# A change to a kernel

A Trainium2 kernel in Tile for eight cores. Each change is traced through the code before it is run; then its result is given, and at the end why.

## The inputs

From the reference program:

~~~python
kernel_name = 'mk_adj_preln_d4_adj_r2_ac5eaf'
~~~

The reference program's inputs, by name, type and shape, before any split over the cores:

~~~text
x: bfloat16 [128, 128, 128]
adj: bfloat16 [128, 128]
L0_gnn_Wg0: bfloat16 [128, 128]
L0_gnn_bg0: bfloat16 [128]
L0_gnn_Wg1: bfloat16 [128, 128]
L0_gnn_bg1: bfloat16 [128]
L0_gnn_Wih: bfloat16 [4, 512, 128]
L0_gnn_Whh: bfloat16 [4, 512, 128]
L0_gnn_bih: bfloat16 [4, 512]
L0_gnn_bhh: bfloat16 [4, 512]
L1_gnn_W1: bfloat16 [128, 128]
L1_gnn_b1: bfloat16 [128]
L1_gnn_W2: bfloat16 [128, 128]
L1_gnn_b2: bfloat16 [128]
L2_gnn_W1: bfloat16 [256, 128]
L2_gnn_b1: bfloat16 [256]
L2_gnn_g1: bfloat16 [256]
L2_gnn_be1: bfloat16 [256]
L2_gnn_W2: bfloat16 [128, 256]
L2_gnn_b2: bfloat16 [128]
L2_gnn_g2: bfloat16 [128]
L2_gnn_be2: bfloat16 [128]
L3_gnn_W1: bfloat16 [128, 256]
L3_gnn_W2: bfloat16 [256, 512]
L3_gnn_W3: bfloat16 [512, 128]
~~~

## The kernel

This version passes the check below. Parts that the changes do not touch are left out, as marked.

~~~python
import numpy as np
from concourse import mybir
F32=mybir.dt.float32; BF16=mybir.dt.bfloat16; I32=mybir.dt.int32
A=mybir.AluOpType; AF=mybir.ActivationFunctionType; AX=mybir.AxisListType
N=128
SC=4.0
F=64
J=16
LAG=2
SHAPES={"cols":([N,64],F32),"lam":([N,F],F32),"SG":([N,64],F32),"e":([N,N+1],F32),"IE":([N,2,N],F32),"BM":([N,2,N],F32),
    "PH":([N,16,2,18],F32),"ST":([N,2,8,2],F32),"Ncf":([N,F],F32),"Nc":([N,F+1],BF16),"iotab":([N,N],BF16),
    "Xn":([N,64],F32),"RS":([N,64],F32),"half":([N,8],F32),
    "lf_W0":([1,2,16],F32),"lf_W1":([1,2,16],F32),"lf_TH":([1,2,16],F32),"lf_FL":([1,1],F32)}
class Eig:
    def __init__(s, tc, pool, psum, adj):
        nc=s.nc=tc.nc; s.tc=tc; s.pool=pool; s.psum=psum
        s.held={}
        def T(n,sh=[N,N],d=F32):
            if n in s.held: return s.held[n]
            t=s.pool.tile(sh,d,name=n)
            return t
        s.T=T
        s.I=T("I"); s.shift=T("shift"); s.iota=T("iota"); s.pts=T("pts",[N,F])
        s.adjb=T("adjb",[N,N],BF16)
        nc.sync.dma_start(s.adjb[:],adj[:,:])
        pl=nc.gpsimd; v=nc.vector
        s.fz=T("fz",[N,512],BF16); v.memset(s.fz[:],0.0)
        rel=T("rel"); fl=dict(allow_small_or_imprecise_dtypes=True)
        pl.iota(rel[:],[[1,N]],base=0,channel_multiplier=-1,**fl)
        v.tensor_scalar(s.I[:],rel[:],0.0,None,A.is_equal)
        s.Ib=T("Ib",[N,N],BF16); v.tensor_scalar(s.Ib[:],rel[:],0.0,None,A.is_equal)
        pl.iota(s.pts[:],[[1,F]],base=0,channel_multiplier=F,**fl)
        pl.iota(s.iota[:],[[1,N]],base=0,channel_multiplier=0,**fl)
        s.pix=T("pix",[N,2]); pl.iota(s.pix[:],[[0,2]],base=0,channel_multiplier=1,**fl)
        v.tensor_scalar(s.shift[:],rel[:],1.0,None,A.is_equal)
    def filler(s,n):
        ft=s.P('fil')
        for a in n: s.mm(ft[:,0:a],s.Ib[:],s.fz[:,0:a])
    def hold(s,names):
        for n in names:
            sh,d=SHAPES.get(n,([N,N],F32)); s.held[n]=s.pool.tile(sh,d,name=n)
    def P(s,tag,n=N):
        return s.psum.tile([N,512],F32,name=tag,tag=tag)
    def mm(s,out,l,r,start=True,stop=True): s.nc.tensor.matmul(out,l,r,start=start,stop=stop)
    def bc(s,ap): return ap.broadcast_to([N,N])
    def setup(s):
        nc=s.nc; v=nc.vector; T=s.T
        s.a=T("a"); v.tensor_copy(s.a[:],s.adjb[:])
        s.filler([512]*9)
        pt=s.P("psA"); nc.tensor.transpose(pt[:,0:N],s.a[:],s.I[:])
        s.filler([512]*5)
        s.at=T("at"); v.tensor_copy(s.at[:],pt[:,0:N])
        c=s.c=T("cols",[N,64]); v.memset(c[:],0.0)
        v.reduce_sum(c[:,0:1],s.a[:],axis=AX.X); v.reduce_sum(c[:,1:2],s.at[:],axis=AX.X)
        jk=s.jk=T("jk")
        v.scalar_tensor_tensor(jk[:],s.a[:],1.0,s.I[:],A.mult,A.mult,accum_out=c[:,2:3])
        deg=c[:,3:4]
        v.tensor_tensor(deg,c[:,0:1],c[:,1:2],A.add); v.tensor_tensor(deg,deg,c[:,2:3],A.subtract)
        v.tensor_scalar(c[:,4:5],deg,1e-30,None,A.max)
        nc.scalar.activation(c[:,5:6],c[:,4:5],AF.Sqrt)
        v.reciprocal(c[:,6:7],c[:,5:6])
        v.tensor_tensor(c[:,9:10],c[:,6:7],c[:,6:7],A.mult); v.tensor_scalar(c[:,9:10],c[:,9:10],c[:,4:5],-0.5,A.mult,A.mult)
        v.scalar_tensor_tensor(c[:,6:7],c[:,9:10],1.5,c[:,6:7],A.add,A.mult)
        v.tensor_scalar(c[:,7:8],deg,0.0,None,A.is_gt)
        di=c[:,8:9]; v.tensor_tensor(di,c[:,6:7],c[:,7:8],A.mult)
        ps=s.P("psB"); s.mm(ps[:,0:N],s.bc(di),s.I[:])
        t=T("As");
        v.tensor_tensor(t[:],s.a[:],s.at[:],A.add)
        v.tensor_scalar(jk[:],s.I[:],deg,2.0,A.mult,A.mult)
        v.tensor_tensor(t[:],jk[:],t[:],A.subtract)
        v.tensor_scalar(t[:],t[:],di,0.5*SC,A.mult,A.mult)
        v.tensor_tensor(t[:],t[:],ps[:,0:N],A.mult)
        v.scalar_tensor_tensor(t[:],s.I[:],-SC,t[:],A.mult,A.add)
        s.As=t
        v.tensor_reduce(c[:,10:11],t[:],AX.X,A.add,apply_absolute_value=True)
        v.scalar_tensor_tensor(jk[:],t[:],1.0,s.I[:],A.mult,A.mult,accum_out=c[:,11:12])
        v.tensor_reduce(c[:,12:13],c[:,11:12],AX.X,A.add,apply_absolute_value=True)
        v.tensor_tensor(c[:,12:13],c[:,10:11],c[:,12:13],A.subtract)
        v.tensor_tensor(c[:,13:14],c[:,11:12],c[:,12:13],A.add)
        v.tensor_tensor(c[:,14:15],c[:,11:12],c[:,12:13],A.subtract)
        ps=s.P("psC"); s.mm(ps[:,0:N],s.bc(c[:,13:14]),s.I[:]); s.mm(ps[:,N:2*N],s.bc(c[:,14:15]),s.I[:])
        v.tensor_reduce(c[:,15:16],ps[:,0:N],AX.X,A.max)
        v.tensor_reduce(c[:,16:17],ps[:,N:2*N],AX.X,A.min)
        v.tensor_tensor(c[:,17:18],c[:,15:16],c[:,16:17],A.subtract)
        v.tensor_scalar(c[:,18:19],c[:,17:18],1.002/(N*F),None,A.mult)
        s.h=c[:,18:19]
        v.tensor_scalar(c[:,19:20],c[:,17:18],-0.001,None,A.mult)
        v.tensor_tensor(c[:,20:21],c[:,16:17],c[:,19:20],A.add); s.lo=c[:,20:21]
        s.lam=T("lam",[N,F]); v.tensor_scalar(s.lam[:],s.pts[:],s.h,s.lo,A.mult,A.add)
    def lanczos(s, steps=N, sturm=True, burst=8, fill=((512,),(512,),(512,),(512,),(512,),(512,))):
        nc=s.nc; v=nc.vector; T=s.T; tc=s.tc; ac=nc.scalar; pl=nc.gpsimd
        X=s.X=T("X"); R=s.R=T("R"); N2=s.N2=T("N2"); ng=s.ng=T("gam"); e2=s.e2=T("e2"); s.ne2=T("ne2")
        BT=[T("BT"),T("BT2")]; jk=T("lsm",[N,64])
        An=T("An"); pl.tensor_scalar(An[:],s.As[:],-1.0,0.0,A.mult,A.add)
        v.tensor_copy(X[:,0:1],s.I[:,0:1]); v.tensor_copy(BT[0][:],s.As[:]); pl.tensor_copy(BT[1][:],s.As[:])
        Ib=s.Ib; fz=s.fz
        v.memset(e2[:,0:1],0.0)
        ft=s.P('fil')
        def filler(n):
            for a in n: s.mm(ft[:,0:a],Ib[:],fz[:,0:a])
        if sturm:
            p=[T("pst%d"%i,[N,F]) for i in range(3)]
            sgn=[T("sgn%d"%i,[N,9*F],BF16) for i in range(2)]
            pl.memset(sgn[0][:,0:F],1.0)
            pl.memset(p[2][:],0.0); pl.memset(p[0][:],1.0)
            psc=T("psc",[N,F]); psc2=T("psc2",[N,F])
            v1=[T("v1%d"%i,[N,F]) for i in range(2)]; us=[T("u%d"%i,[N,F]) for i in range(2)]; prod=T("prod",[N,8*F],BF16)
            cnt=s.P("x5"); s.cntps=cnt
        def st_u(k):
            pk=p[k%3]
            if k%32==0 and k>0:
                pm=p[(k+2)%3]
                v.tensor_tensor(pm[:],pm[:],psc2[:],A.mult)
                v.tensor_tensor(pk[:],pk[:],psc2[:],A.mult)
            v.scalar_tensor_tensor(us[k%2][:],s.lam[:],ng[:,k:k+1],pk[:],A.add,A.mult)
            if k>0: ac.activation(v1[k%2][:],p[(k+2)%3][:],AF.Copy,scale=e2[:,k:k+1])
        def st_p(k):
            pk=p[k%3]; pn=p[(k+1)%3]; u=us[k%2]
            if k>0: v.tensor_tensor(pn[:],u[:],v1[k%2][:],A.subtract)
            else: v.tensor_copy(pn[:],u[:])
            ch=k//8; sl=k%8; sg=sgn[ch%2]; so=sgn[(ch+1)%2]
            ac.activation(sg[:,(sl+1)*F:(sl+2)*F],pn[:],AF.Sign)
            if sl==7:
                if k<N-1: ac.activation(so[:,0:F],pn[:],AF.Sign)
            m=k%32
            if m==28: v.scalar_tensor_tensor(psc[:],pn[:],-1.0,pn[:],A.mult,A.max)
            elif m==29: v.scalar_tensor_tensor(psc[:],pn[:],-1.0,psc[:],A.mult,A.max)
            elif m==30:
                v.tensor_tensor(psc[:],psc[:],pk[:],A.max)
                v.tensor_scalar(psc2[:].bitcast(I32),psc[:].bitcast(I32),0x7F800000,0x7F800000,A.bitwise_and,A.bitwise_xor)
        def st_c(k):
            ch=k//8; sg=sgn[ch%2]
            (v if ch==15 else pl).tensor_tensor(prod[:],sg[:,0:8*F],sg[:,F:9*F],A.mult)
        def st_m(k):
            ch=k//8
            for j in range(8): s.mm(cnt[:,0:F],Ib[:],prod[:,j*F:(j+1)*F],start=(ch==0 and j==0),stop=(ch==15 and j==7))
        pend=None
        with tc.manual_schedule(engines={mybir.EngineType.PE,mybir.EngineType.DVE}):
          for k in range(0,steps,2):
            x=X[:,k:k+1]; x1=X[:,k+1:k+2]; xp=X[:,k-1:k]; r=R[:,k:k+1]; r1=R[:,k+1:k+2]; rp=R[:,k-1:k]
            o=16*((k//2)%4); w=jk[:,o:o+1]; un=jk[:,o+1:o+2]; t=jk[:,o+2:o+3]; yr=jk[:,o+3:o+4]; yr1=jk[:,o+4:o+5]; tc0=jk[:,o+5:o+6]
            last=k==steps-2; resc=k%8==0 and k>0
            pw=s.P("psC"); s.mm(pw[:,0:1],BT[0][:],x)
            if k==0: filler([512]*burst)
            pn=s.P("n0"); s.mm(pn[:,0:1],s.bc(x),x)
            filler(fill[0])
            pa=s.P("psA"); s.mm(pa[:,0:1],An[:],x)
            if pend is not None:
                v.scalar_tensor_tensor(BT[1][:],pend[0],pend[1],BT[0][:],A.mult,A.add)
            v.reciprocal(r,pn[:,0:1])
            if k>0:
                c0=e2[:,k:k+1]
                if resc:
                    v.tensor_tensor(tc0,pn[:,0:1],rp,A.mult); v.tensor_tensor(tc0,tc0,N2[:,k-2:k-1],A.mult); c0=tc0
                    pl.tensor_tensor(e2[:,k:k+1],tc0,N2[:,k-2:k-1],A.mult)
                else: v.tensor_tensor(c0,pn[:,0:1],rp,A.mult)
                v.scalar_tensor_tensor(w,xp,c0,pw[:,0:1],A.mult,A.subtract)
            else: v.tensor_scalar(w,pw[:,0:1],-1.0,None,A.mult)
            if k%8==6: ac.copy(N2[:,k:k+1],pn[:,0:1])
            ac.activation(yr,pa[:,0:1],AF.Copy,scale=r)
            pd=s.P("psD"); s.mm(pd[:,0:1],s.bc(x),w)
            if not last: filler(fill[1])
            pv=s.P("n1"); s.mm(pv[:,0:1],BT[1][:],w)
            pb=s.P("psB"); nc.tensor.transpose(pb[:,0:N],x.broadcast_to([N,N]),s.I[:])
            filler(fill[2])
            if sturm and k>=2: st_u(k-2); st_p(k-2)
            v.tensor_tensor(ng[:,k:k+1],pd[:,0:1],r,A.mult)
            v.scalar_tensor_tensor(x1,x,ng[:,k:k+1],w,A.mult,A.subtract)
            v.scalar_tensor_tensor(un,w,ng[:,k:k+1],pv[:,0:1],A.mult,A.add)
            pn1=s.P("n0"); s.mm(pn1[:,0:1],s.bc(x1),x1)
            pd1=s.P("psD"); s.mm(pd1[:,0:1],s.bc(x1),un)
            filler(fill[3])
            if not last:
                v.scalar_tensor_tensor(BT[0][:],pb[:,0:N],yr,BT[1][:],A.mult,A.add)
                pa=s.P("psA"); s.mm(pa[:,0:1],An[:],x1)
                pb=s.P("psB"); nc.tensor.transpose(pb[:,0:N],x1.broadcast_to([N,N]),s.I[:])
            if sturm and k>=10 and k%8==2: st_m(k-3)
            else: filler(fill[4])
            v.tensor_tensor(e2[:,k+1:k+2],pn1[:,0:1],r,A.mult)
            v.reciprocal(r1,pn1[:,0:1])
            v.tensor_tensor(ng[:,k+1:k+2],pd1[:,0:1],r1,A.mult)
            if not last:
                v.scalar_tensor_tensor(t,x,e2[:,k+1:k+2],un,A.mult,A.add)
                x2=X[:,k+2:k+3]
                if k%8==6:
                    v.scalar_tensor_tensor(t,x1,ng[:,k+1:k+2],t,A.mult,A.subtract)
                    v.tensor_tensor(x2,t,r,A.mult)
                else: v.scalar_tensor_tensor(x2,x1,ng[:,k+1:k+2],t,A.mult,A.subtract)
                ac.activation(yr1,pa[:,0:1],AF.Copy,scale=r1)
                pend=(pb[:,0:N],yr1)
            if sturm and k>=2:
                st_u(k-1); st_p(k-1)
                if (k-1)%8==7: st_c(k-1)
          if sturm:
            for j in (2,1): st_u(steps-j); st_p(steps-j)
            st_c(steps-1); st_m(steps-1)
            s.neg(steps); s.vprep()
          else: s.neg(steps)
    def neg(s,steps): s.nc.vector.tensor_scalar(s.ne2[:,0:steps],s.e2[:,0:steps],-1.0,None,A.mult)
    def tracker(s,lo,hi):
        nc=s.nc; v=nc.vector; T=s.T
        G=T("G"); Xn=T("Xn",[N,64]); RS=T("RS",[N,64]); trk=T("trk",[N,16*8]); half=T("half",[N,8])
        if lo==0:
            v.tensor_copy(G[:],s.I[:]); nc.gpsimd.memset(s.SG[:],0.0); nc.gpsimd.memset(half[:],0.5); v.memset(s.SG[:,0:1],1.0)
        for b in range(lo,hi,8):
            nc.gpsimd.tensor_tensor(RS[:,b:b+8],s.R[:,b:b+8],half[:],A.pow)
            nc.gpsimd.tensor_tensor(Xn[:,b:b+8],s.X[:,b:b+8],RS[:,b:b+8],A.mult)
            for kk in range(max(b,1),b+8):
                s.track(kk,Xn,G,trk)
    def track(s,k,Xn,G,trk):
        nc=s.nc; v=nc.vector
        q=Xn[:,k:k+1]; m=N-k
        pg=s.P("x5"); s.mm(pg[:,0:m],s.bc(q),G[:,k:])
        t=trk[:,16*(k%8):16*(k%8)+16]; al=pg[:,0:1]
        v.tensor_scalar(t[:,0:1],s.SG[:,k-1:k],-2e-6,None,A.mult)
        v.tensor_scalar(t[:,1:2],al,t[:,0:1],2.0,A.is_ge,A.mult)
        v.tensor_scalar(t[:,2:3],t[:,1:2],-1.0,None,A.add)
        v.tensor_scalar(s.SG[:,k:k+1],t[:,2:3],-1.0,None,A.mult)
        v.tensor_scalar(t[:,3:4],al,t[:,2:3],1.0,A.mult,A.add)
        v.reciprocal(t[:,4:5],t[:,3:4])
        v.scalar_tensor_tensor(t[:,5:6],G[:,k:k+1],t[:,2:3],q,A.mult,A.add)
        v.tensor_scalar(t[:,6:7],t[:,5:6],t[:,4:5],-1.0,A.mult,A.mult)
        v.scalar_tensor_tensor(G[:,k+1:],pg[:,1:m],t[:,6:7],G[:,k+1:],A.mult,A.add)
    def counts(s):
        s.nc.vector.tensor_copy(s.T("Ncf",[N,F])[:],s.cntps[:,0:F])
    def bprep(s):
        nc=s.nc; v=nc.vector; T=s.T
        s.Nc=T("Nc",[N,F+1],BF16); v.tensor_copy(s.Nc[:,F:F+1],s.pix[:,0:1])
        s.iotab=T("iotab",[N,N],BF16); nc.gpsimd.tensor_copy(s.iotab[:],s.iota[:])
    def bins(s):
        nc=s.nc; v=nc.vector; T=s.T; c=s.c
        nf=T("Ncf",[N,F])
        v.tensor_scalar(s.Nc[:,0:F],nf[:],0.5,64.0,A.mult,A.add)
        last=c[:,22:23]; v.tensor_scalar(last,nf[:,F-1:F],0.5,64.0,A.mult,A.add)
        ps=s.P("psA"); s.mm(ps[:,0:1],s.shift[:],last)
        G2=T("bG2",[N,N],BF16); v.tensor_scalar(G2[:],s.iotab[:],last,None,A.is_lt)
        H=T("bH",[N,N],BF16)
        v.scalar_tensor_tensor(H[:],s.iotab[:],ps[:,0:1],G2[:],A.is_ge,A.mult)
        ps=s.P("psB"); s.mm(ps[:,0:F+1],H[:],s.Nc[:])
        tmp=T("tmpF",[N,F])
        v.tensor_scalar(tmp[:],ps[:,0:F],s.pix[:,0:1],0.0,A.is_le,A.add,accum_out=c[:,31:32])
# ... lines 242 to 244 left out
    def vprep(s):
        nc=s.nc; v=nc.vector; T=s.T
        e=s.e=T("e",[N,N+1]); v.memset(e[:,0:1],1.0); v.memset(e[:,N:N+1],1.0)
        nc.scalar.activation(e[:,1:N],s.ne2[:,1:N],AF.Sqrt,scale=-1.0)
        ie=T("ie",[N,N+1]); v.reciprocal(ie[:],e[:])
        s.IE=T("IE",[N,2,N]); s.BM=T("BM",[N,2,N])
        nc.gpsimd.tensor_copy(s.IE[:,0,:],ie[:,1:N+1]); nc.gpsimd.tensor_copy(s.IE[:,1,::-1],ie[:,0:N])
        v.tensor_tensor(s.BM[:,0,:],e[:,0:N],ie[:,1:N+1],A.mult); v.memset(s.BM[:,0,0:1],0.0)
        v.tensor_tensor(s.BM[:,1,::-1],e[:,1:N+1],ie[:,0:N],A.mult); v.memset(s.BM[:,1,0:1],0.0)
        S=s.S=8; L=s.L=16
        s.PH=T("PH",[N,2*S,2,L+2]); nc.gpsimd.memset(s.PH[:,:,:,0:2],0.0)
        nc.gpsimd.memset(s.PH[:,:,0,1:2],1.0); nc.gpsimd.memset(s.PH[:,:,1,0:1],1.0)
        s.ST=T("ST",[N,2,S,2]); nc.gpsimd.memset(s.ST[:],0.0); nc.gpsimd.memset(s.ST[:,:,0,0:1],1.0)
    def vecs(s):
        nc=s.nc; v=nc.vector; T=s.T; c=s.c; S=s.S; L=s.L; PH=s.PH; ST=s.ST; e=s.e
        D=T("D"); v.tensor_scalar(D[:],s.ng[:],s.l0,None,A.add)
        C=T("C",[N,2,N])
        v.tensor_tensor(C[:,0,:],D[:],s.IE[:,0,:],A.mult); v.tensor_tensor(C[:,1,:],D[:,::-1],s.IE[:,1,:],A.mult)
        Cv=C[:].rearrange("p d (s l) -> p (d s) l",l=L); Bv=s.BM[:].rearrange("p d (s l) -> p (d s) l",l=L)
        bc2=lambda ap: ap.unsqueeze(2).broadcast_to([N,2*S,2])
        t1=T("vt1",[N,2*S,2]); t2=[T("vt2%d"%i,[N,2*S,2]) for i in range(2)]
        for i in range(L):
# ... lines 267 to 269 left out
        M=T("vM",[N,2*S,2,2]); mx=T("vmx",[N,2*S]);
        v.tensor_reduce(mx[:],PH[:,:,:,L:L+2],AX.XY,A.max,apply_absolute_value=True)
        v.reciprocal(mx[:],mx[:])
        v.tensor_tensor(M[:],PH[:,:,:,L+1:L-1:-1],mx[:].unsqueeze(2).unsqueeze(3).broadcast_to([N,2*S,2,2]),A.mult)
        Mv=M[:].rearrange("p (d s) b c -> p d s b c",d=2)
        u1=T("vu1",[N,2,2]); u2=T("vu2",[N,2,2])
        for k in range(S-1):
            v.tensor_tensor(u1[:],Mv[:,:,k,0,:],ST[:,:,k,0:1].broadcast_to([N,2,2]),A.mult)
            v.tensor_tensor(u2[:],Mv[:,:,k,1,:],ST[:,:,k,1:2].broadcast_to([N,2,2]),A.mult)
            v.tensor_tensor(ST[:,:,k+1,:],u1[:],u2[:],A.add)
        STv=ST[:].rearrange("p d s c -> p (d s) c")
        w1=T("vw1",[N,2*S,L+1]); w2=T("vw2",[N,2*S,L+1])
        v.tensor_tensor(w1[:],PH[:,:,0,1:],STv[:,:,0:1].broadcast_to([N,2*S,L+1]),A.mult)
        nc.gpsimd.tensor_tensor(w2[:],PH[:,:,1,1:],STv[:,:,1:2].broadcast_to([N,2*S,L+1]),A.mult)
        v.tensor_tensor(w1[:],w1[:],w2[:],A.add)
        R=T("vR",[N,2,N]); Rv=R[:].rearrange("p d (s l) -> p (d s) l",l=L)
        v.reciprocal(Rv,w1[:,:,1:])
        v.tensor_tensor(Rv,w1[:,:,0:L],Rv,A.mult)
        v.memset(R[:,:,N-1:N],0.0)
# ... lines 289 to 301 left out
        v.scalar_tensor_tensor(g[:],g[:],1.0,oh[:],A.mult,A.mult,accum_out=c[:,32:33])
        nc.scalar.activation(c[:,26:27],c[:,25:26],AF.Sqrt); v.reciprocal(c[:,27:28],c[:,26:27])
        v.tensor_scalar(z[:],z[:],c[:,27:28],None,A.mult)
        s.lamz=c[:,35:36]
        v.tensor_tensor(c[:,34:35],c[:,27:28],c[:,27:28],A.mult); v.tensor_tensor(c[:,34:35],c[:,34:35],c[:,32:33],A.mult)
        v.tensor_tensor(s.lamz,s.l0,c[:,34:35],A.subtract)
        ps=s.P("psD"); s.mm(ps[:,0:N],s.bc(s.l0),s.I[:])
        s.lmx=T("lmx",[N,1]); v.tensor_reduce(s.lmx[:],ps[:,0:N],AX.X,A.max)
        xt=s.P("psA"); nc.tensor.transpose(xt[:,0:N],s.X[:],s.I[:])
        QT=s.QT=T("QT"); v.tensor_copy(QT[:],xt[:,0:N])
        v.scalar_tensor_tensor(g[:],QT[:],1.0,QT[:],A.mult,A.mult,accum_out=c[:,28:29])
        nc.scalar.activation(c[:,29:30],c[:,28:29],AF.Sqrt); v.reciprocal(c[:,30:31],c[:,29:30])
        v.tensor_scalar(QT[:],QT[:],c[:,30:31],None,A.mult)
        pz=s.P("psB"); nc.tensor.transpose(pz[:,0:N],z[:],s.I[:])
        ZT=T("ZT"); v.tensor_copy(ZT[:],pz[:,0:N])
        pu=s.P("psC"); pt=s.P("psD"); s.mm(pu[:,0:N],QT[:],ZT[:]); s.mm(pt[:,0:N],ZT[:],QT[:])
        s.U=T("U"); s.UT=T("UT"); nc.scalar.copy(s.U[:],pu[:,0:N]); nc.scalar.copy(s.UT[:],pt[:,0:N])
        s.gaps(s.lamz,0)
    def gaps(s,lam,it):
        nc=s.nc; v=nc.vector
        LR=s.LR=s.T("LR%d"%it); W=s.W=s.T("Wg%d"%it)
        pc=s.P("fil"); s.mm(pc[:,0:N],s.bc(lam),s.I[:])
        nc.scalar.copy(LR[:],pc[:,0:N])
        v.scalar_tensor_tensor(W[:],LR[:],lam,s.I[:],A.subtract,A.add)
        v.reciprocal(W[:],W[:])
        nc.gpsimd.tensor_tensor(W[:],W[:],s.I[:],A.subtract)
    def refine(s,it):
        nc=s.nc; v=nc.vector; c=s.c; ac=nc.scalar
        if it==0: s.rt=[s.T("rt%d"%i) for i in range(5)]
        AX_,GL,D,E,jk=s.rt; W=s.W; LR=s.LR
        pa=s.P("psA"); s.mm(pa[:,0:N],s.As[:],s.U[:]); pg=s.P("psB"); s.mm(pg[:,0:N],s.U[:],s.U[:])
        ac.copy(AX_[:],pa[:,0:N])
        v.tensor_tensor(GL[:],pg[:,0:N],LR[:],A.mult)
        pb=s.P("psC"); s.mm(pb[:,0:N],s.U[:],AX_[:])
        v.scalar_tensor_tensor(jk[:],pg[:,0:N],1.0,s.I[:],A.mult,A.mult,accum_out=c[:,33:34])
        v.tensor_scalar(c[:,36:37],c[:,33:34],-0.5,1.5,A.mult,A.add)
        ac.activation(D[:],s.I[:],AF.Copy,scale=c[:,36:37])
        v.tensor_tensor(E[:],pb[:,0:N],GL[:],A.subtract)
        v.tensor_tensor(E[:],E[:],W[:],A.mult)
        v.tensor_scalar(E[:],E[:],0.5,-0.5,A.min,A.max)
        v.tensor_tensor(E[:],E[:],D[:],A.add)
        pu=s.P("psA"); pt=s.P("psD"); s.mm(pu[:,0:N],s.UT[:],E[:]); s.mm(pt[:,0:N],E[:],s.UT[:])
        if it==0:
            v.scalar_tensor_tensor(jk[:],pb[:,0:N],1.0,s.I[:],A.mult,A.mult,accum_out=c[:,32:33])
            v.reciprocal(c[:,34:35],c[:,33:34]); v.tensor_tensor(c[:,38:39],c[:,32:33],c[:,34:35],A.mult)
        ac.copy(s.U[:],pu[:,0:N]); ac.copy(s.UT[:],pt[:,0:N])
        if it==0: s.gaps(c[:,38:39],1)
    def raw(s,pack):
# ... lines 350 to 353 left out
        nc.gpsimd.tensor_copy(sel[:,3:4],s.I[:,0:1])
        ps=s.P("psD"); s.mm(ps[:,0:4],qt[:],sel[:])
        qc=T("qc",[N,4]); v.tensor_copy(qc[:],ps[:,0:4])
        w=T("sw",[N,16])
        v.tensor_scalar(w[:,1:2],s.lmx[:],SC,None,A.add)
        v.tensor_tensor(w[:,2:3],w[:,1:2],w[:,1:2],A.mult)
        ps=s.P("psB"); s.mm(ps[:,0:4],s.U[:],qc[:])
        sv=T("sv",[N,4]); v.tensor_copy(sv[:],ps[:,0:4])
        sq=T("sq",[N,4]); v.tensor_tensor(sq[:],sv[:],sv[:],A.mult)
# ... lines 363 to 378 left out
class Leaf:
    n=16; ITERS=30
    fresh=True
    def __init__(s,e): s.e=e; s.nc=e.nc; s.T=e.T
    def again(s): s.fresh=True
    def prep(s):
        e=s.e; nc=s.nc; v=nc.vector; T=s.T; n=s.n
        d=s.d=T("lf_d",[N,n]); b=s.b=T("lf_b",[N,n]); c=s.c=T("lf_c",[N,16])
        s.ne=e.ne2
        nc.scalar.activation(b[:],e.ne2[:,1:n+1],AF.Sqrt,scale=-1.0)
        v.tensor_scalar(d[:],e.ng[:,0:n],-1.0,SC,A.mult,A.add)
        v.tensor_tensor(d[:,n-1:n],d[:,n-1:n],b[:,n-1:n],A.subtract)
        lam=T("lf_lam",[N,F]); v.tensor_scalar(lam[:],e.lam[:],SC,None,A.add)
# ... lines 392 to 394 left out
        for k in range(n):
            pk=p[k%3]; pm=p[(k+2)%3]; pn=p[(k+1)%3]
            v.scalar_tensor_tensor(u[:],lam[:],d[:,k:k+1],pk[:],A.subtract,A.mult)
            v.scalar_tensor_tensor(pn[:],pm[:],s.ne[:,k:k+1],u[:],A.mult,A.add)
            nc.scalar.activation(sg[:,(k+1)*F:(k+2)*F],pn[:],AF.Sign)
        pr=T("lf_pr",[N,n*F],BF16)
        v.tensor_tensor(pr[:],sg[:,0:n*F],sg[:,F:(n+1)*F],A.mult)
# ... lines 402 to 405 left out
        on=T("lf_on",[N,1]); v.memset(on[:],1.0)
        ps=e.P("psA"); s.e.mm(ps[0:n,0:1],le[:],on[:])
        th=s.th=T("lf_th",[n,1])
        v.tensor_scalar(th[:],ps[0:n,0:1],-0.5,e.h[0:n,:],A.add,A.mult)
# ... lines 410 to 413 left out
        s.W=[T("lf_W%d"%i,[1,2,n]) for i in range(2)]; s.TH=T("lf_TH",[1,2,n])
        ps=e.P("psB")
        e.mm(ps[0:1,0:n],z[:,n-1:n],I); e.mm(ps[0:1,n:2*n],z[:,0:1],I); e.mm(ps[0:1,2*n:3*n],th[:],I); e.mm(ps[0:1,3*n:4*n],th[:],I)
        v.tensor_copy(s.W[0][:].rearrange("p a b -> p (a b)"),ps[0:1,0:2*n]); v.tensor_copy(s.TH[:].rearrange("p a b -> p (a b)"),ps[0:1,2*n:4*n])
        s.FL=T("lf_FL",[1,1]); v.memset(s.FL[:],1.0)
    def twist(s,it):
# ... lines 420 to 427 left out
        for k in range(n-1):
            kb=n-1-k
            v.reciprocal(rf[:,k:k+1],qf[:,k:k+1]); v.reciprocal(rb[:,kb:kb+1],qb[:,kb:kb+1])
            v.tensor_scalar(qf[:,k+1:k+2],rf[:,k:k+1],ne[:,k+1:k+2],D[:,k+1:k+2],A.mult,A.add)
            v.tensor_scalar(qb[:,kb-1:kb],rb[:,kb:kb+1],ne[:,kb:kb+1],D[:,kb-1:kb],A.mult,A.add)
# ... lines 433 to 437 left out
        v.scalar_tensor_tensor(g,g,1.0,g2,A.mult,A.mult,accum_out=c[:,1:2])
# ... lines 439 to 443 left out
        v.scalar_tensor_tensor(g,z,1.0,z,A.mult,A.mult,accum_out=c[:,2:3])
        v.reciprocal(c[:,3:4],c[:,2:3])
        v.tensor_scalar(s.th[:],c[:,1:2],c[:,3:4],s.th[:],A.mult,A.add)
        if it==1:
            nc.scalar.activation(c[:,4:5],c[:,3:4],AF.Sqrt)
            v.tensor_scalar(z,z,c[:,4:5],None,A.mult)
    def iterate(s,it):
# ... lines 451 to 454 left out
        SQ=s.SQ; S=s.S; V=s.V; W=s.W[it%2]; Wo=s.W[(it+1)%2]; TH=s.TH; th=TH[:,0,:]
        o=32*(it%2); sc=lambda i,j=1: S[:,o+i:o+i+j]
        w=W[:,0,:]; vv=V[:,0,:]; a=sc(6); d1=sc(7)
        v.tensor_tensor(SQ[:,0:2,:],W[:],W[:],A.mult)
        v.tensor_reduce(sc(25),w,AX.X,A.max,apply_absolute_value=True)
        v.tensor_tensor(SQ[:,2:4,:],SQ[:,0:2,:],TH[:],A.mult)
        v.tensor_reduce(sc(20),SQ[:,0,:],AX.X,A.max)
        v.tensor_reduce(sc(0,4),SQ[:],AX.X,A.add)
        v.reciprocal(sc(4,2),sc(0,2))
        v.reciprocal(sc(26),sc(25))
        v.tensor_tensor(sc(6,2),sc(2,2),sc(4,2),A.mult)
        v.scalar_tensor_tensor(vv,th,a,w,A.subtract,A.mult)
# ... lines 467 to 470 left out
        v.scalar_tensor_tensor(V[:,2,:],V[:,1,:],1.0,th,A.mult,A.mult,accum_out=sc(9))
        v.reciprocal(sc(10),sc(8))
        v.scalar_tensor_tensor(V[:,8,:],V[:,1,:],sc(4),V[:,6,:],A.mult,A.mult,accum_out=sc(14))
        v.tensor_tensor(sc(11),sc(8),sc(4),A.mult)
# ... lines 475 to 487 left out
        v.tensor_scalar(V[:,8,:],vv,sc(14),1e8,A.mult,A.mult)
        v.reciprocal(sc(23),sc(21))
        v.scalar_tensor_tensor(V[:,8,:],w,sc(22),V[:,8,:],A.mult,A.add)
        v.tensor_scalar(V[:,6,:],V[:,6,:],sc(22),1.0,A.max,A.min)
        v.scalar_tensor_tensor(V[:,3,:],sc(19).broadcast_to([1,n]),sc(23),V[:,2,:],A.mult,A.add)
        v.tensor_scalar(sc(28),sc(14),1e-8,None,A.add)
        v.scalar_tensor_tensor(V[:,3,:],V[:,3,:],0.0,V[:,3,:],A.is_equal,A.add)
        v.scalar_tensor_tensor(V[:,8,:],V[:,8,:],sc(26),V[:,6,:],A.mult,A.mult)
        v.reciprocal(V[:,7,:],V[:,3,:])
        v.scalar_tensor_tensor(V[:,9,:],W[:,1,:],sc(28),V[:,6,:],A.mult,A.mult)
        v.tensor_tensor(Wo[:,0,:],V[:,7,:],V[:,8,:],A.mult)
# ... lines 499 to 503 left out
    def finish(s,pack):
        e=s.e; nc=s.nc
        on=s.T("lf_o1",[1,N]); nc.vector.memset(on[:],1.0)
        ps=e.P("psC"); e.mm(ps[:,0:1],on[:],s.FL[:])
        nc.vector.tensor_copy(pack[:,N+7:N+8],ps[:,0:1])
import concourse.bass as bass
from concourse.replica_groups import get_cc_xor_peer_info
from concourse.kernels.custom_comms.mesh import tile_mesh_alltoall_device
RG=[list(range(8))]
B=16
s_end=object(); ST1=1; ST3=2
class Net:
    def __init__(s, tc, pool, psum, ins, e):
        s.nc=tc.nc; s.tc=tc; s.pool=pool; s.psum=psum; s.ins=ins; s.e=e; s.i=0; s.evi=0
        s.tags=["n0","n1"]; s.evm=None; s.keep={}; s.pat="va"
    def T(s,n,sh,d=BF16):
        if n in s.keep: return s.keep[n]
        return s.pool.tile(sh,d,name=n)
    def hold(s,n,sh,d=BF16): s.keep[n]=s.pool.tile(sh,d,name=n)
    def np(s,d=F32):
        t=s.tags[s.i%len(s.tags)]; s.i+=1
        return s.psum.tile([N,512] if d==F32 else [N,1024],d,name=t,tag=t)
    def mm(s,out,l,r,start=True,stop=True): s.nc.tensor.matmul(out,l,r,start=start,stop=stop)
    def ev(s,out,in_,relu=False,bias=None,eng=None):
        nc=s.nc
        eng=eng or s.evm
        if eng is None:
            eng=s.pat[s.evi%len(s.pat)]; s.evi+=1
        if eng=="a":
            nc.scalar.activation(out,in_,AF.Relu if relu else AF.Identity,bias=bias if bias is not None else 0.0)
        elif relu:
            if bias is None: nc.vector.tensor_scalar(out,in_,0.0,None,A.max)
            else: nc.vector.tensor_scalar(out,in_,bias,0.0,A.add,A.max)
        elif bias is not None: nc.vector.tensor_scalar(out,in_,bias,None,A.add)
        else: nc.vector.tensor_copy(out,in_)
    def w(s,n,sh,src):
        t=s.T("w_"+n,sh); s.nc.sync.dma_start(t[:],src); return t
    def load0(s):
# ... lines 542 to 549 left out
        s.bg0=T("bg0",[2,N]); s.bg1=T("bg1",[1,4,N])
        dq(s.bg0[:],ins["L0_gnn_bg0"][None,:].broadcast_to([2,N]))
        dq(s.bg1[:],ins["L0_gnn_bg1"][None,None,:].broadcast_to([1,4,N]))
        s.whh=w("whh",[N,16,N],ins["L0_gnn_Whh"].rearrange("p (g u) h -> u (p g) h",u=N))
        s.b2=T("b2",[16,2,N])
        dq(s.b2[:,0,:],ins["L0_gnn_bih"].rearrange("p (g u) -> (p g) u",u=N))
        dq(s.b2[:,1,:],ins["L0_gnn_bhh"].rearrange("p (g u) -> (p g) u",u=N))
    def load1(s):
# ... lines 558 to 563 left out
        dq(s.vec[5:7,:],ins["L2_gnn_be1"].rearrange("(a u) -> a u",u=N))
        s.b2r=T("b2r",[1,4,N]); dq(s.b2r[:],ins["L1_gnn_b2"][None,None,:].broadcast_to([1,4,N]))
        s.L2W1=w("l2w1",[N,2,N],ins["L2_gnn_W1"].rearrange("(a u) d -> u a d",u=N))
        s.L2W2=w("l2w2",[N,2*N],ins["L2_gnn_W2"][:,:])
# ... lines 568 to 570 left out
    def prep0(s):
# ... lines 572 to 582 left out
        for src,dst,p0 in ((s.wih,s.wihT,0),(s.whh,s.whhT,1)):
            for p in range(p0,4):
                pt=s.np(BF16)
                for g in range(4): nc.tensor.transpose(pt[:,g*N:(g+1)*N],src[:,4*p+g,:],Ib[:])
                s.ev(dst[:,4*p:4*p+4,:].rearrange("a b c -> a (b c)"),pt[:,0:512])
        bs=T("bs",[16,N],F32); v.tensor_tensor(bs[:],s.b2[:,0,:],s.b2[:,1,:],A.add)
        ps=s.np(); nc.tensor.transpose(ps[:,0:16],bs[:],e.I[0:16,0:16])
        s.bl=T("bl",[N,16],F32); v.tensor_copy(s.bl[:],ps[:,0:16])
    def prep1(s):
        nc=s.nc; v=nc.vector; T=s.T; e=s.e; Ib=e.Ib
        nc.gpsimd.memset(s.keep["ones1"][:],1.0); s.ones1=s.keep["ones1"]
        vf=T("vf",[8,N],F32); v.tensor_copy(vf[0:7,:],s.vec[0:7,:])
        ps=s.np(); nc.tensor.transpose(ps[:,0:7],vf[0:7,:],e.I[0:7,0:7])
        s.vc=T("vc",[N,8],F32); s.ev(s.vc[:,0:7],ps[:,0:7])
        s.w1T=T("w1T",[N,2,N]); s.w2T=T("w2T",[N,2,N])
        pt=s.np(BF16)
        for a in range(2):
            nc.tensor.transpose(pt[:,a*N:(a+1)*N],s.L2W1[:,a,:],Ib[:])
            nc.tensor.transpose(pt[:,(2+a)*N:(3+a)*N],s.L2W2[:,a*N:(a+1)*N],Ib[:])
        s.ev(s.w1T[:].rearrange("a b c -> a (b c)"),pt[:,0:256]); s.ev(s.w2T[:].rearrange("a b c -> a (b c)"),pt[:,256:512])
        c=e.c
        d=T("dg2",[N,4],F32)
        v.tensor_scalar(d[:,0:1],c[:,3:4],1.0,None,A.add)
        nc.scalar.activation(d[:,1:2],d[:,0:1],AF.Sqrt); v.reciprocal(d[:,2:3],d[:,1:2])
        ps=s.np(); s.mm(ps[:,0:N],d[:,2:3].broadcast_to([N,N]),e.I[:])
        ah=T("ahf",[N,N],F32); nc.gpsimd.tensor_tensor(ah[:],e.at[:],e.I[:],A.add)
        nc.gpsimd.tensor_scalar(ah[:],ah[:],d[:,2:3],0.0,A.mult,A.add)
        s.ahT=T("ahT",[N,N]); v.tensor_tensor(s.ahT[:],ah[:],ps[:,0:N],A.mult)
        s.wtT=T("wtT",[N,N]); nc.gpsimd.tensor_tensor(s.wtT[:],e.at[:],e.at[:],A.mult)
    def l0(s):
# ... lines 613 to 615 left out
        for g in range(NL//4):
            g1=T("g1_%d"%(g%2),[N,512]); s.agg(g1[:],h0,g,s.adjT[:])
            ps=s.np(); s.mm(ps[:],s.Wg0[:],g1[:],True,False)
            s.mm(ps[:],s.bg0[:],s.rs2[:].rearrange(f),False,True)
            h1=T("h1_%d"%(g%2),[N,512]); s.ev(h1[:],ps[:],relu=True)
            ps=s.np()
            s.mm(ps[:],s.on1[:],s.bg1[:].rearrange(f),True,False)
            for j in range(4): s.mm(ps[:,j*N:(j+1)*N],h1[:,j*N:(j+1)*N],s.Wg1[:],False,j==3)
            y2=T("y2_%d"%(g%2),[N,512]); s.ev(y2[:],ps[:])
            ps=s.np()
            for j in range(4): s.mm(ps[:,j*N:(j+1)*N],y2[:,j*N:(j+1)*N],s.adjT[:])
            s.ev(h2[:,4*g:4*g+4,:].rearrange(f),ps[:],relu=True)
        k=0
        for p in range(1,5):
            nw=N//p; sizes={1:[4]*7,2:[7]*4,3:[10,9,9],4:[14,14]}[p]
            G=[]; b0=0
            for nb in sizes: G.append(dict(b=b0,nb=nb,h=None,c=None)); b0+=nb
            for t in range(p):
                for S in G:
# ... lines 635 to 637 left out
                    for gi,nm in ((0,"i"),(2,"g"),(1,"f"),(3,"o")):
                        if nm=="f" and t==0: continue
                        ps=s.np(); pv=ps[:,0:n].rearrange("p (a b) -> p a b",b=nw)
                        s.mm(pv,s.wihT[:,4*(p-1)+gi,:],x,True,t==0)
                        if t: s.mm(pv,s.whhT[:,4*(p-1)+gi,:],S["h"][:,0:n].rearrange("p (a b) -> p a b",b=nw),False,True)
                        o=T("lg_%s%d"%(nm,k%2),[N,512])
                        nc.scalar.activation(o[:,0:n],ps[:,0:n],AF.Tanh if nm=="g" else AF.Sigmoid,bias=s.bl[:,4*(p-1)+gi:4*(p-1)+gi+1])
                        gates[nm]=o
                    c=T("lc_%d"%(k%5),[N,512],F32)
# ... lines 647 to 653 left out
                    if t==p-1:
                        v.tensor_tensor(x,ov.rearrange("p (a b) -> p a b",b=nw),th[:,0:n].rearrange("p (a b) -> p a b",b=nw),A.mult)
                    else:
                        hp=T("lh_%d"%(k%5),[N,512])
                        v.tensor_tensor(hp[:,0:n],ov,th[:,0:n],A.mult)
                        S["h"]=hp
                    S["c"]=c; k+=1
        s.addT(s.x1,s.xb,h2,B)
        for g in range(3):
            pt=s.np(BF16)
            for j in range(4): nc.tensor.transpose(pt[:,j*N:(j+1)*N],h2[:,B+4*g+j,:],s.e.Ib[:])
            v.tensor_tensor(s.snd[:,5+g,:],pt[:,0:512],s.xb[:,B+4*g:B+4*g+4,:].rearrange(f),A.add)
    def take4(s):
        nc=s.nc; v=nc.vector; T=s.T; pl=nc.gpsimd; ac=nc.scalar
        r3=s.rcv[:,0:4,:].rearrange("p a (b c) -> p (a b) c",c=N)
        sm=T("l1sm",[N,B],F32); sq=T("l1sq",[N,B],F32); jk=T("l1jk",[N,N])
        for b in range(B):
            ac.activation(s.x1[:,b,:],r3[:,b,:],AF.Copy,accum_out=sm[:,b:b+1])
            ac.activation(jk[:],r3[:,b,:],AF.Square,accum_out=sq[:,b:b+1])
        mv=T("l1mv",[N,3,B],F32)
        pl.tensor_scalar(mv[:,0,:],sm[:],1.0/N,0.0,A.mult,A.add)
        pl.tensor_tensor(mv[:,1,:],mv[:,0,:],mv[:,0,:],A.mult)
        pl.tensor_scalar(mv[:,2,:],sq[:],1.0/N,0.0,A.mult,A.add)
        pl.tensor_tensor(mv[:,1,:],mv[:,2,:],mv[:,1,:],A.subtract)
        pl.tensor_scalar(mv[:,1,:],mv[:,1,:],0.0,1e-5,A.max,A.add)
        ac.activation(mv[:,2,:],mv[:,1,:],AF.Sqrt)
        r=T("l1r",[N,2,B],F32); v.reciprocal(r[:,0,:],mv[:,2,:])
        pl.tensor_tensor(r[:,1,:],mv[:,0,:],r[:,0,:],A.mult); pl.tensor_scalar(r[:,1,:],r[:,1,:],-1.0,0.0,A.mult,A.add)
        for b in range(B):
            ac.activation(s.h[:,b,:],r3[:,b,:],AF.Relu,bias=r[:,1,b:b+1],scale=r[:,0,b:b+1])
    def ln(s,src,nm,B=B,h=None):
        nc=s.nc; v=nc.vector; T=s.T
# ... lines 686 to 690 left out
        nc.scalar.activation(r[:],mv[:,:,1],AF.Sqrt,bias=eps[:])
        v.reciprocal(r[:],r[:])
        v.scalar_tensor_tensor(nb[:],mv[:,:,0],-1.0,r[:],A.mult,A.mult)
        h=h or s.h
        for b in range(B):
            if b%2==0 or s.evm: nc.scalar.activation(h[:,b,:],src[:,b,:],AF.Relu,bias=nb[:,b:b+1],scale=r[:,b:b+1])
            else:
                v.tensor_scalar(h[:,b,:],src[:,b,:],r[:,b:b+1],nb[:,b:b+1],A.mult,A.add)
                v.tensor_scalar(h[:,b,:],h[:,b,:],0.0,None,A.max)
        return h
    def warm(s,k,src):
        ft=s.psum.tile([N,512],F32,name="fil",tag="fil")
        for i in range(k): s.mm(ft[:],s.e.Ib[:],src)
    def lng(s,src,nm,g):
# ... lines 705 to 709 left out
        nc.scalar.activation(r[:,q],mv[:,q,1],AF.Sqrt,bias=s.eps[:])
        v.reciprocal(r[:,q],r[:,q])
        v.scalar_tensor_tensor(nb[:,q],mv[:,q,0],-1.0,r[:,q],A.mult,A.mult)
        for b in range(4*g,4*g+4):
            if b%2==0: nc.scalar.activation(s.h[:,b,:],src[:,b,:],AF.Relu,bias=nb[:,b:b+1],scale=r[:,b:b+1])
            else:
                v.tensor_scalar(s.h[:,b,:],src[:,b,:],r[:,b:b+1],nb[:,b:b+1],A.mult,A.add)
                v.tensor_scalar(s.h[:,b,:],s.h[:,b,:],0.0,None,A.max)
    def agg(s,out,h,g,rhs):
        ps=s.np()
        for j in range(4): s.mm(ps[:,j*N:(j+1)*N],h[:,4*g+j,:],rhs)
        s.ev(out,ps[:])
    def addT(s,dst,src,hT,B=B):
        nc=s.nc
        for g in range(B//4):
            pt=s.np(BF16)
            for j in range(4): nc.tensor.transpose(pt[:,j*N:(j+1)*N],hT[:,4*g+j,:],s.e.Ib[:])
            f="p a b -> p (a b)"
            nc.vector.tensor_tensor(dst[:,4*g:4*g+4,:].rearrange(f),pt[:,0:512],src[:,4*g:4*g+4,:].rearrange(f),A.add)
    def l1b(s,g):
        nc=s.nc; v=nc.vector; T=s.T; e=s.e; h=s.h
        Ub=s.Ub; UTb=s.UTb
        s.x2=s.x1; f="p a b -> p (a b)"
        ag=T("ag1_%d"%g,[N,512]); s.agg(ag[:],h,g,Ub[:])
        yield
        ps=s.np(); s.mm(ps[:],s.L1W1[:],ag[:])
        hm=T("hm1_%d"%g,[N,512]); s.ev(hm[:],ps[:],relu=True,bias=s.vc[:,0:1])
        yield
        s.warm(1,hm[:])
        ps=s.np(); s.mm(ps[:],s.ones1[:],s.b2r[:].rearrange(f),True,False)
        for j in range(4): s.mm(ps[:,j*N:(j+1)*N],hm[:,j*N:(j+1)*N],s.L1W2[:],False,j==3)
        o=T("o1_%d"%g,[N,512]); s.ev(o[:],ps[:])
        yield
        ps=s.np(); s.mm(ps[:],UTb[:],o[:])
        v.tensor_tensor(s.x2[:,4*g:4*g+4,:].rearrange(f),ps[:],s.x1[:,4*g:4*g+4,:].rearrange(f),A.add)
        yield
    @staticmethod
    def drive(gens,stagger):
        t=0; gens=list(gens); live=set(range(len(gens)))
        while live:
            for g in sorted(live):
                if t>=g*stagger and next(gens[g],s_end) is s_end: live.discard(g)
            t+=1
    def bnx(s,st,k,nm):
# ... lines 754 to 767 left out
        eps=T("eps_"+nm,[N,1],F32); nc.gpsimd.memset(eps[:],1e-5)
        nc.scalar.activation(va[:],va[:],AF.Sqrt,bias=eps[:],scale=0.125)
        v.reciprocal(va[:],va[:])
        return m,va
    def l2(s):
# ... lines 773 to 775 left out
        def part(g):
            yield from s.l1b(g)
            s.lng(s.x2,"l2",g)
            yield
            ag=T("ag2_%d"%g,[N,512]); s.agg(ag[:],h,g,s.ahT[:])
            yield
            s.warm(1,ag[:])
            for a in range(2):
                ps=s.np(); s.mm(ps[:],s.w1T[:,a,:],ag[:])
                v.bn_stats(st[:,a,g,:],ps[:])
                nc.scalar.copy(xw[:,a,g*512:(g+1)*512],ps[:])
            yield
        s.pat="a"
# ... lines 789 to 811 left out
        def add(g):
            ps=s.np()
            for j in range(4):
                s.mm(ps[:,j*N:(j+1)*N],o[:,4*g+j,:],dg[:],j==0,False)
            s.mm(ps[:],s.ones1[:],row[:].unsqueeze(1).broadcast_to([1,4,N]),False,True)
            v.tensor_tensor(s.x3[:,4*g:4*g+4,:].rearrange(f),ps[:],s.x2[:,4*g:4*g+4,:].rearrange(f),A.add)
        s.add=add
    def l3(s,out):
        nc=s.nc; v=nc.vector; T=s.T; e=s.e; tc=s.tc; f="p a b -> p (a b)"; h=s.h
        every=[nc.dram_tensor("every%d"%g,[8,4,N,N],BF16) for g in range(4)]; mine=[T("mine%d"%g,[N,4,N]) for g in range(4)]
        with tc.collective(replica_groups=RG,shared_outs=[t[:] for t in every],sems=4) as cc:
            EP=mybir.EngineType
# ... lines 824 to 891 left out
LEAF=5; TRK=6; MAIN=7; NL=28
def input_shard_spec():
    return {}
def kernel(tc, ins, outs):
    nc=tc.nc
    pid=nc.partition_id()
    with tc.sbuf_pool(name="sb",bufs=1) as pool, tc.psum_pool(name="ps",bufs=1) as psum:
# ... lines 899 to 901 left out
        pack=pool.tile([N,N+8],BF16,name="pack"); nc.gpsimd.memset(pack[:],0.0)
        n.snd=pool.tile([N,8,512],BF16,name="snd"); n.rcv=pool.tile([N,8,512],BF16,name="rcv"); nc.gpsimd.memset(n.snd[:],0.0)
        n.on1=pool.tile([1,N],BF16,name="on1"); nc.gpsimd.memset(n.on1[:],1.0)
        n.hold("x1",[N,B,N],F32); n.hold("h_ln",[N,B,N]); n.hold("ones1",[1,N]); n.hold("vc",[N,8],F32)
        n.hold("w1T",[N,2,N]); n.hold("w2T",[N,2,N]); n.hold("ahT",[N,N]); n.hold("wtT",[N,N])
        n.x1=n.keep["x1"]; n.h=n.keep["h_ln"]
# ... lines 908 to 910 left out
        CUT=27; TC=40
        def arm(p): e.pool=n.pool=p
# ... lines 913 to 950 left out
~~~

## The check

Each version is built for the chip and then run in the instruction-level simulator with its race detector on. The run must end, and the outputs must be finite and agree with the reference within bounds. A version can fail by a data race, a semaphore race, a deadlock, NaN or inf, wrong values, a read of memory that it has not written, or a refusal by the build. The simulator fills memory that was never written with NaN and refuses most reads of bytes that still belong to an earlier tile. Tile gives a tile its slot at its first write; tiles of one tag take their slots in the order in which the code first writes them, while other ready work may be reordered; a deadlock over slots is found when the kernel is built.

## Change 1, to the kernel above

~~~diff
--- before.py
+++ after.py
@@ -87,12 +87,11 @@
         v.tensor_scalar(c[:,19:20],c[:,17:18],-0.001,None,A.mult)
         v.tensor_tensor(c[:,20:21],c[:,16:17],c[:,19:20],A.add); s.lo=c[:,20:21]
         s.lam=T("lam",[N,F]); v.tensor_scalar(s.lam[:],s.pts[:],s.h,s.lo,A.mult,A.add)
-    def lanczos(s, steps=N, sturm=True, burst=8, fill=((512,),(512,),(512,),(512,),(512,),(512,))):
+    def lanczos(s, steps=N, sturm=True, burst=14, fill=((),(512,256),(512,512,512))):
         nc=s.nc; v=nc.vector; T=s.T; tc=s.tc; ac=nc.scalar; pl=nc.gpsimd
         X=s.X=T("X"); R=s.R=T("R"); N2=s.N2=T("N2"); ng=s.ng=T("gam"); e2=s.e2=T("e2"); s.ne2=T("ne2")
-        BT=[T("BT"),T("BT2")]; jk=T("lsm",[N,64])
-        An=T("An"); pl.tensor_scalar(An[:],s.As[:],-1.0,0.0,A.mult,A.add)
-        v.tensor_copy(X[:,0:1],s.I[:,0:1]); v.tensor_copy(BT[0][:],s.As[:]); pl.tensor_copy(BT[1][:],s.As[:])
+        BT=T("BT"); jk=T("lsm",[N,64])
+        v.tensor_copy(X[:,0:1],s.I[:,0:1]); v.tensor_copy(BT[:],s.As[:])
         Ib=s.Ib; fz=s.fz
         v.memset(e2[:,0:1],0.0)
         ft=s.P('fil')
@@ -134,65 +133,58 @@
         def st_m(k):
             ch=k//8
             for j in range(8): s.mm(cnt[:,0:F],Ib[:],prod[:,j*F:(j+1)*F],start=(ch==0 and j==0),stop=(ch==15 and j==7))
-        pend=None
         with tc.manual_schedule(engines={mybir.EngineType.PE,mybir.EngineType.DVE}):
           for k in range(0,steps,2):
             x=X[:,k:k+1]; x1=X[:,k+1:k+2]; xp=X[:,k-1:k]; r=R[:,k:k+1]; r1=R[:,k+1:k+2]; rp=R[:,k-1:k]
-            o=16*((k//2)%4); w=jk[:,o:o+1]; un=jk[:,o+1:o+2]; t=jk[:,o+2:o+3]; yr=jk[:,o+3:o+4]; yr1=jk[:,o+4:o+5]; tc0=jk[:,o+5:o+6]
+            o=16*((k//2)%4); wu=jk[:,o:o+2]; w=jk[:,o:o+1]; t=jk[:,o+2:o+3]; y=jk[:,o+3:o+4]; y1=jk[:,o+4:o+5]; tc0=jk[:,o+5:o+6]; z=jk[:,o+6:o+7]; rx=jk[:,o+7:o+8]; xu=jk[:,o+8:o+10]; un=jk[:,o+9:o+10]
             last=k==steps-2; resc=k%8==0 and k>0
-            pw=s.P("psC"); s.mm(pw[:,0:1],BT[0][:],x)
+            if k>0:
+                rpx=rp
+                if resc: rpx=rx; pl.tensor_tensor(rx,rp,N2[:,k-2:k-1],A.mult)
+                ac.activation(z,xp,AF.Copy,scale=rpx)
+            pw=s.P("psC"); s.mm(pw[:,0:1],BT[:],x)
             if k==0: filler([512]*burst)
             pn=s.P("n0"); s.mm(pn[:,0:1],s.bc(x),x)
             filler(fill[0])
-            pa=s.P("psA"); s.mm(pa[:,0:1],An[:],x)
-            if pend is not None:
-                v.scalar_tensor_tensor(BT[1][:],pend[0],pend[1],BT[0][:],A.mult,A.add)
+            if sturm and k>=4: st_u(k-3); st_p(k-3)
+            v.tensor_scalar(w,pw[:,0:1],-1.0,None,A.mult)
+            pd=s.P("psD"); s.mm(pd[:,0:1],s.bc(x),w)
+            pv=s.P("n1"); s.mm(pv[:,0:1],BT[:],w)
+            pb=s.P("psB"); nc.tensor.transpose(pb[:,0:N],x.broadcast_to([N,N]),s.I[:])
+            filler(fill[1])
             v.reciprocal(r,pn[:,0:1])
             if k>0:
-                c0=e2[:,k:k+1]
                 if resc:
-                    v.tensor_tensor(tc0,pn[:,0:1],rp,A.mult); v.tensor_tensor(tc0,tc0,N2[:,k-2:k-1],A.mult); c0=tc0
-                    pl.tensor_tensor(e2[:,k:k+1],tc0,N2[:,k-2:k-1],A.mult)
-                else: v.tensor_tensor(c0,pn[:,0:1],rp,A.mult)
-                v.scalar_tensor_tensor(w,xp,c0,pw[:,0:1],A.mult,A.subtract)
-            else: v.tensor_scalar(w,pw[:,0:1],-1.0,None,A.mult)
+                    v.tensor_tensor(tc0,pn[:,0:1],rpx,A.mult); pl.tensor_tensor(e2[:,k:k+1],tc0,N2[:,k-2:k-1],A.mult)
+                else: v.tensor_tensor(e2[:,k:k+1],pn[:,0:1],rp,A.mult)
             if k%8==6: ac.copy(N2[:,k:k+1],pn[:,0:1])
-            ac.activation(yr,pa[:,0:1],AF.Copy,scale=r)
-            pd=s.P("psD"); s.mm(pd[:,0:1],s.bc(x),w)
-            if not last: filler(fill[1])
-            pv=s.P("n1"); s.mm(pv[:,0:1],BT[1][:],w)
-            pb=s.P("psB"); nc.tensor.transpose(pb[:,0:N],x.broadcast_to([N,N]),s.I[:])
-            filler(fill[2])
-            if sturm and k>=2: st_u(k-2); st_p(k-2)
+            if k>0: v.scalar_tensor_tensor(y,w,r,z,A.mult,A.subtract)
+            else: v.tensor_tensor(y,w,r,A.mult)
             v.tensor_tensor(ng[:,k:k+1],pd[:,0:1],r,A.mult)
             v.scalar_tensor_tensor(x1,x,ng[:,k:k+1],w,A.mult,A.subtract)
             v.scalar_tensor_tensor(un,w,ng[:,k:k+1],pv[:,0:1],A.mult,A.add)
-            pn1=s.P("n0"); s.mm(pn1[:,0:1],s.bc(x1),x1)
-            pd1=s.P("psD"); s.mm(pd1[:,0:1],s.bc(x1),un)
-            filler(fill[3])
-            if not last:
-                v.scalar_tensor_tensor(BT[0][:],pb[:,0:N],yr,BT[1][:],A.mult,A.add)
-                pa=s.P("psA"); s.mm(pa[:,0:1],An[:],x1)
-                pb=s.P("psB"); nc.tensor.transpose(pb[:,0:N],x1.broadcast_to([N,N]),s.I[:])
-            if sturm and k>=10 and k%8==2: st_m(k-3)
-            else: filler(fill[4])
+            ac.copy(xu[:,0:1],x1)
+            pn1=s.P("psA"); s.mm(pn1[:,0:2],s.bc(x1),xu)
+            if not last: pb1=s.P("n0"); nc.tensor.transpose(pb1[:,0:N],x1.broadcast_to([N,N]),s.I[:])
+            if sturm and k>=12 and k%8==4: st_m(k-5); filler(fill[2][1:])
+            else: filler(fill[2])
+            if not last: v.scalar_tensor_tensor(BT[:],pb[:,0:N],y,BT[:],A.mult,A.add)
+            if sturm and k>=2: st_u(k-2); st_p(k-2)
+            if sturm and k>=4 and (k-3)%8==7: st_c(k-3)
+            v.reciprocal(r1,pn1[:,0:1])
             v.tensor_tensor(e2[:,k+1:k+2],pn1[:,0:1],r,A.mult)
-            v.reciprocal(r1,pn1[:,0:1])
-            v.tensor_tensor(ng[:,k+1:k+2],pd1[:,0:1],r1,A.mult)
+            if not last: v.tensor_tensor(y1,un,r1,A.mult)
+            v.tensor_tensor(ng[:,k+1:k+2],pn1[:,1:2],r1,A.mult)
             if not last:
                 v.scalar_tensor_tensor(t,x,e2[:,k+1:k+2],un,A.mult,A.add)
                 x2=X[:,k+2:k+3]
+                v.scalar_tensor_tensor(BT[:],pb1[:,0:N],y1,BT[:],A.mult,A.add)
                 if k%8==6:
                     v.scalar_tensor_tensor(t,x1,ng[:,k+1:k+2],t,A.mult,A.subtract)
                     v.tensor_tensor(x2,t,r,A.mult)
                 else: v.scalar_tensor_tensor(x2,x1,ng[:,k+1:k+2],t,A.mult,A.subtract)
-                ac.activation(yr1,pa[:,0:1],AF.Copy,scale=r1)
-                pend=(pb[:,0:N],yr1)
-            if sturm and k>=2:
-                st_u(k-1); st_p(k-1)
-                if (k-1)%8==7: st_c(k-1)
           if sturm:
-            for j in (2,1): st_u(steps-j); st_p(steps-j)
+            for j in (3,2,1): st_u(steps-j); st_p(steps-j)
             st_c(steps-1); st_m(steps-1)
             s.neg(steps); s.vprep()
           else: s.neg(steps)
~~~

### Trace

1. Hunks, in the diff's order.
- Signature: `burst` 8 to 14, `fill` from six tuples to three, the first empty.
- Buffers: `BT` becomes one tile; `BT2` and `An` and their GpSimd writes go.
- Scratch `jk` (tile `lsm`): 16-column slots, now with `wu,w,t,y,y1,tc0,z,rx,xu,un`.
- Body, first half: `z` on ACT, `rx` on GpSimd, `w` is a bare negation, `y` replaces `yr`, and `st_u/st_p(k-3)` moves to the front.
- Body, second half: `pn1` moves from `n0` to `psA` with two columns; `pb1` uses `n0`; `pd1` and both `pa` go; `st_m(k-5)` at `k%8==4`; `st_c(k-3)`; `BT` is updated in place twice.
- Tail: `(2,1)` becomes `(3,2,1)`.

2. Scratch columns. `o=16*((k//2)%4)` gives 0, 16, 32, 48. The highest use is `un=jk[:,o+9:o+10]`, so column 57 of 64. `xu=jk[:,o+8:o+10]` overlaps `un` by intent: ACT writes column o+8 with `ac.copy(xu[:,0:1],x1)`, DVE writes o+9 as `un`, and both precede `s.mm(pn1[:,0:2],s.bc(x1),xu)`. `wu` is never used. `z` is written only for k>0 and read only in the `if k>0` branch; k=0 uses `v.tensor_tensor(y,w,r,A.mult)`. No column is read unwritten.

3. Operands. `rx` comes from GpSimd reading R and N2, both SBUF. `z` is an ACT copy with a [128,1] SBUF scale. `tc0` is a DVE product with one PSUM input, then GpSimd multiplies SBUF columns. Each `scalar_tensor_tensor` on BT has one PSUM tensor (`pb` or `pb1`), an SBUF scalar and SBUF BT. The matmul output has two fp32 columns, within one bank. Each operand meets its engine's memory rules; the Trainium skill's PSUM page forbids GpSimd there, and no GpSimd line names a PSUM tile.

4. Does sharing `n0` between `pn` and `pb1` deadlock? PE and DVE keep the written order and each tag has one buffer. Readers of `pn` are `v.reciprocal(r,...)`, the e2 or tc0 product, and at k%8==6 the ACT copy to N2. All are written before `x1`, and `pb1` transposes `x1`. `pb1` is read by the second BT update, before the next trip's `pn`. The ACT copy depends only on `pn`.
Remaining tags: psC `pw` is read by `w`; psD `pd` by `ng[k]`; n1 `pv` by `un`; psB `pb` by the first BT update; psA `pn1` by e2, r1 and ng[k+1]. Every reader precedes the next write of its tag in code order, so code order itself is a valid order and there is no cycle.
At the last trip `pb` is unread and `pb1` is skipped; an unread tile waits for no reader.

5. Does overwriting BT race with PE? `pw` and `pv` read BT in trip k; the first update follows both in code and has the write-after-read dependency that Tile tracks. The second update reads BT after the first on the same engine, and Tile tracks that dependency also. Next trip's `pw` reads BT after both. ACT copying N2 and DVE reading the same `pn` bank could collide, but Tile serialises different-engine accesses of one bank within a tensor.

6. Sturm indices. k=2: step 0. k=4: 1, 2. k=6: 3, 4. k=64: 61, 62. k=126: 123, 124. Tail: 125, 126, 127. Each step occurs once and in order, so the three-way rotation of `p` holds. Step k-3 needs ng and e2 of column k-3, produced in trip k-4; step k-2 needs trip k-2. The rescale at step 32 uses psc2 from step 30, which is earlier.

7. Sign chunks. `(k-3)%8==7` means k%8==2: k=10 gives st_c(7), after st_p(7) and st_p(8) of that trip. st_p(8) writes the other sgn tile, so chunk 0 stays whole; `sgn[0]` is next written by st_p(15) at k=18. `st_m` at k=12 takes 12-5=7, at k=20 takes 15, at k=124 takes 119. Chunks 0 to 14 therefore make fifteen matmul groups, and the tail does chunk 15 with `stop`. Prod is rewritten at k=18, after k=12 read it. Start on chunk 0 and stop on chunk 15 are each met once.

8. Is the recurrence still right? Let P remove x_0..x_{k-1}. BT holds As plus the sum of y_j x_j^T, where y_j should equal -As x_j/|x_j|^2. Now BT at the top includes x_{k-1}, so `w=-pw` is -P As x directly, where the old code subtracted `xp*c0`. As x equals P As x plus xp·|x|²·rp, so -As x·r = w·r - xp·rp, which is `v.scalar_tensor_tensor(y,w,r,z,A.mult,A.subtract)` with z = xp·rp. The product with `An` is thus replaced correctly.
Second half: x1 = x·ng - w. `un = w·ng + BT^T w` equals -P As x1, and x itself is not yet removed, so `y1=un*r1` is the full -As x1·r1 with no extra term. Its x part is taken out of x2 by `t=x*e2+un`. This matches.
ng[k+1] = (x1·un)·r1, the former pd1 product.

9. Rescaling. At k%8==6, x2 is multiplied by r_k. At the next trip x' = r·x, so xp·As x' = |x'|²/r = |x'|²·N2. Hence z must be xp·rp·N2: `rx=rp*N2[:,k-2]`. Then tc0 = pn·rp·N2 and e2 = tc0·N2 = |x'|²·rp·N2², the unscaled β². N2[k-2] was written at the preceding k%8==6 trip; first use k=8 reads N2 column 6. This agrees with the old code.

10. Does deflating by the recurrence lose orthogonality? BT^T x becomes (As - Q T Q^T)x instead of (I - QQ^T)As x. The two agree up to the residual of As Q = QT, which is rounding plus reorthogonalisation corrections lying in span Q; the latter meet x only at second order. A near-breakdown of β would weaken this, since z assumes xp·As x = |x|². Old code made the same assumption in `c0` but used an explicit As x for deflation. Printed lines cannot settle the spectrum of the drawn graphs, so a modest numerical risk remains.

11. Fill and names. Indices used are 0, 1, 2 and `fill[2][1:]`; an empty tuple loops zero times. Fillers write only `ft`, 512 columns at most. `kernel` is partly left out, so its calls are not visible; the old body indexed up to fill[4], so any fill tuple it accepted has indices 0 to 2. Printed code names neither `An` nor `BT2` elsewhere. SBUF use falls by two [128,128] fp32 tiles.

12. Weighing. No slot cycle, unwritten read or illegal operand appears, and the algebra closes in both halves and across rescaling. The riskiest new access is `pb1` in `n0` after `pn`; it closes because `v.reciprocal(r,pn[:,0:1])` and the e2 lines precede `x1`. The residual doubt is float32 accuracy of the changed deflation, where wrong values would show first. The forecast is a pass.

Verdict before the run: it passes the check (chance of passing: 82 in 100).

### Result

The version passed the check.

## Why change 1 passed

A near version read memory that it had not written, or went out of bounds:

~~~text
concourse.bass_interp.WorkerFailure: Worker process crashed during simulation: 8 (exit code 1)
Worker 8 raised RuntimeError: Attempt to read data for sbuf tensor prod_5091 (id: 377) accessed memory that's uninitialized
~~~

From that version to this one:

~~~diff
--- before.py
+++ after.py
@@ -167,9 +167,8 @@
             pn1=s.P("psA"); s.mm(pn1[:,0:2],s.bc(x1),xu)
             if not last: pb1=s.P("n0"); nc.tensor.transpose(pb1[:,0:N],x1.broadcast_to([N,N]),s.I[:])
-            if sturm and k>=10 and k%8==2: st_m(k-3); filler(fill[2][1:])
+            if sturm and k>=12 and k%8==4: st_m(k-5); filler(fill[2][1:])
             else: filler(fill[2])
             if not last: v.scalar_tensor_tensor(BT[:],pb[:,0:N],y,BT[:],A.mult,A.add)
             if sturm and k>=2: st_u(k-2); st_p(k-2)
-            if sturm and k>=2 and (k-2)%8==6: pass
             if sturm and k>=4 and (k-3)%8==7: st_c(k-3)
             v.reciprocal(r1,pn1[:,0:1])
~~~

The easiest break is the order of `st_c`, which writes `prod`, and `st_m`, which reads it. This change delays Sturm steps, so `st_c(k-3)` under `(k-3)%8==7` first runs at k=10, below the `st_m` line of that trip. The line that keeps it right is `if sturm and k>=12 and k%8==4: st_m(k-5)`: at k=12 it takes 12-5=7, chunk 0, whose product was written at k=10. The next write of `prod` is at k=18, after that read.

The near version kept `if sturm and k>=10 and k%8==2: st_m(k-3)`. At k=10 the PE matmuls read `prod` before any line had written it, and the message names `prod` as uninitialized. The removed `pass` line is inert. At k=18 that version would have read the product of chunk 0 in the place of chunk 1, because `st_c(15)` comes later in that trip (not run).

The kernel before this change used that same `st_m(k-3)` safely, because `st_c(k-1)` under `(k-1)%8==7` ran at k=8, one trip earlier.

The rule comes from the message and the code: a matmul's read of a tile, as here of `prod`, needs an earlier written producer. The recurrence also holds: `z` supplies the term that `y` needs.

On a chip. No chip run of this version is shown, and a pass in the simulator leaves that open.

The trace in hindsight. The forecast was right. Step 7 decided it: it set `st_c(7)` at k=10, `st_m` at k=12 and the next rewrite at k=18, and all recount correctly, fifteen chunks in the loop and chunk 15 in the tail. The last step named `pb1` in `n0` as the riskiest access and passed over `prod`, where the near version failed. Step 10's doubt about accuracy is settled for the check's inputs only; other graphs were not run. Step 11 argued about the hidden `lanczos` call from the printed body, and the pass bears that out.

To carry over. When a software-pipelined stage is delayed, find the first trip in which its producer writes the shared tile and compare the code position of every consumer in that same trip, then check the consumer still runs before the next rewrite.
